# A change to a kernel

A Trainium2 kernel in raw Bass. Each change is traced through the code before it is run; then its result is given, and at the end why.

## The inputs

The reference program's inputs, by name, type and shape:

~~~text
x: float32 [6250, 32]
src: int32 [200000]
dst: int32 [200000]
edge_attr_3: float32 [200000, 3]
edge_weight1: float32 [200000, 1]
L0_gnn_stn1_w: float32 [125, 1, 64]
L0_gnn_stn1_b: float32 [64]
L0_gnn_stn2_w: float32 [125, 64, 64]
L0_gnn_stn2_b: float32 [64]
L0_gnn_stn3_w: float32 [64, 64]
L0_gnn_stn3_b: float32 [64]
L0_gnn_stn4_w: float32 [64, 3]
L0_gnn_stn4_b: float32 [3]
L0_gnn_conv_w: float32 [125, 32, 32]
L0_gnn_conv_b: float32 [32]
L1_gnn_W1: float32 [96, 32]
L1_gnn_b1: float32 [32]
L1_gnn_W2: float32 [32, 32]
L1_gnn_b2: float32 [32]
L1_gnn_W3: float32 [32, 32]
L1_gnn_b3: float32 [32]
L1_gnn_W4: float32 [32, 32]
L1_gnn_b4: float32 [32]
~~~

## The kernel

This version passes the check below. Parts that the changes do not touch are left out, as marked.

~~~python
from contextlib import ExitStack
import numpy as np
import concourse.bass as bass
from concourse import mybir
F32 = mybir.dt.float32
F16 = mybir.dt.float16
BF16 = mybir.dt.bfloat16
I32 = mybir.dt.int32
U32 = mybir.dt.uint32
ALU = mybir.AluOpType
ACT = mybir.ActivationFunctionType
AX = mybir.AxisListType.X
PE, DVE, ACTE, POOL = (mybir.EngineType.PE, mybir.EngineType.DVE, mybir.EngineType.Activation,
                       mybir.EngineType.Pool)
ds = bass.ds
P = 128
N, F, H = 6250, 32, 64
# ... lines 18 to 35 stand in the diff
NQ = -(-NT // P)
NCOL = max(NQ, 4)
GSLOT = 16
GT = P // GSLOT
HI = N // 64 + 1
PAD_NODE = HI * 64 - 1
NCK = -(-(-(-(E + GSLOT * N) // GSLOT)) // (2 * P)) * 2
NTS = NCK * CH
# ... lines 44 to 47 left out
RANKS = NSB * BLOCK_E
NPAIRS = NCK // 2
# ... lines 50 to 56 stand in the diff
assert (STEPS - EARLY) // DEEP == NCK // DEEP and NCK % DEEP == 0
FAR = 6.5e7
ROWS, COLS = HI + NA, 64 + ND1
assert ROWS <= P
# ... lines 61 to 72 left out
    def __init__(self, eng, sem, base=0, turns=None):
        self.eng, self.sem, self.base, self.n, self.turns = eng, sem, base, 0, turns
    def add(self, ins):
        ins.then_inc(self.sem, 1)
        self.n += 1
# ... lines 78 to 81 left out
    def do(self, ins):
        self.add(ins)
        self.wait()
def load_values(nc, engine, ap, most):
    _, values = nc.values_load_multi_w_load_instructions(
        ap, engines=(engine,), min_val=0, max_val=most,
        skip_runtime_bounds_check_because="the tables are clamped where they are made")
    return values
# ... lines 90 to 111 left out
def program(nc, x, src, dst, attr, wt, stn1_w, stn1_b, stn2_w, stn2_b, stn3_w, stn3_b, stn4_w,
            stn4_b, conv_w, conv_b, W1, b1, W2, b2, W3, b3, W4, b4, out):
    root = ExitStack()
    with root:
        g = Program(nc=nc)
        def sb(name, shape, dt=F32, ctx=root):
            return ctx.enter_context(nc.sbuf_tensor(name, shape, dt))
        used = []
        def sem(name):
            used.append(nc.alloc_semaphore(name=name))
            return used[-1]
# ... lines 123 to 128 left out
        g.sb, g.sem = sb, sem
        g.spare = sb("spare", [1, 2 * DEEP])
        def open_sent(pool, sent, at=0):
# ... lines 132 to 135 left out
        g.ranked = nc.dram_tensor("edges_by_rank", (RANKS + GSLOT, ROW_W), F32).ap()
        g.dst_idx = nc.dram_tensor("dst_by_rank", (NSB, P, CH), U32).ap()
        g.near_ranked = nc.dram_tensor("near_by_rank", (RANKS, H + F), F32).ap()
        g.local_rows = nc.dram_tensor("local_rows", (2, NQ * P, P), F16).ap()
# ... lines 140 to 146 stand in the diff
        g.h1_rows = nc.dram_tensor("h1_rows", (NBLK * P, H + F), F32).ap()
        g.near_h = nc.dram_tensor("near_h", (P * NTS, F), F32).ap()
        g.dst_rows = nc.dram_tensor("dst_rows", (NTS, P), F16).ap()
        g.t_rows = nc.dram_tensor("t_rows", (NBLK * P, 4), F32).ap()
        g.iota = sb("iota", [P, DST_SB], I32)
        g.iota16 = sb("iota16", [P, DST_SB], F16)
        g.iotaf = sb("iotaf", [P, DST_SB])
        g.nodecol_i = sb("nodecol_i", [P, NCOL], I32)
        g.nodecol = sb("nodecol", [P, NCOL])
        g.ident = sb("ident", [P, P])
        g.before = sb("before", [P, P], F16)
# ... lines 158 to 172 left out
        g.edges = sb("slot_edges", [P, NTS + 2 * CH, ROW_W], F32)
# ... lines 174 to 188 left out
            end_first_layer(g, c1, conv_b)
        recycle()
# ... lines 191 to 197 stand in the diff
                second_layer(g, c1, W1, b1, W2, b2, W3, b3, W4, b4, out)
def sort_edges(g, c, x, src, dst, attr, wt):
    nc, sem = g.nc, g.sem
    sb = lambda n, s, d=F32: g.sb(n, s, d, c)
# ... lines 202 to 209 left out
    acc = c.enter_context(nc.psum_tensor("acc_s", [P, 2, 512], F32))
    ptr = c.enter_context(nc.psum_tensor("ptr_s", [P, 2, 512], F32))
    pg = c.enter_context(nc.psum_tensor("pg_s", [P, 2, 2, 512], F32))
    HALF = STEP // 2
# ... lines 214 to 216 left out
        for hot, first, n, of in ((hot_row, 0, HI, hi16), (hot_row, HI, NA, sa16), (hot_col, 0, 64, lo),
                                  (hot_col, 64, ND1, sd16)):
# ... lines 219 to 223 left out
        for q, (bank, at) in enumerate(cells):
# ... lines 225 to 229 left out
    src_i, dst_i, tmp_i = (sbl(n, [P, ET], I32) for n in ("src_i", "dst_i", "tmp_i"))
# ... lines 231 to 238 left out
    s_hot, s_free, s_cells, s_rows = sem("s_hot_sa"), sem("s_hot_sa_free"), sem("s_cells"), sem("s_row_of_edge")
# ... lines 240 to 242 left out
    with nc.Block() as block:
        @block.sync
        def _(sp):
# ... lines 246 to 252 left out
            for buf, rows, done in ((attr_in[:, :, :], attr, s_attr), (wt_in[:, :].unsqueeze(2), wt, s_wt)):
                sp.dma_start(buf[0:FULL_E],
                             rows[0:FULL_E * ET, :].rearrange("(p t) k -> p t k", p=FULL_E)).then_inc(done, 16)
                if REST_E:
                    sp.dma_start(buf[FULL_E:FULL_E + 1, 0:REST_E],
                                 rows[FULL_E * ET:E, :].unsqueeze(0)).then_inc(done, 16)
# ... lines 259 to 276 left out
        def _(pool):
            pool.iota(g.iota[:, :], [[1, DST_SB]], 0, 0).then_inc(s_id, 1)
# ... lines 279 to 289 left out
            pool.tensor_copy(row_of[:, :, 3], dst_i[:, :]).then_inc(s_rows, 1)
        @block.scalar
        def _(act):
            act.wait_ge(s_wt, PARTS * 16)
            act.activation(edge[:, :, 2], wt_in[:, :], ACT.Copy).then_inc(s_copied, 1)
        @block.vector
# ... lines 296 to 302 stand in the diff
            dve.sem_inc(s_zeroed, 1)
            dve.wait_ge(s_id, 2)
            st.add(dve.tensor_copy(g.iota16[:, :], g.iota[:, :]))
            st.add(dve.tensor_copy(g.nodecol[:, :], g.nodecol_i[:, :]))
# ... lines 307 to 337 left out
            with dve.Fori(0, STEPS // 2) as i:
                for half in range(2):
                    k = i * 2 + half
                    dve.wait_ge(s_free, k + 1)
                    bucket_cells(dve, k, half).then_inc(s_hot, 1)
        @block.tensor
        def _(pe):
# ... lines 345 to 349 left out
            with pe.Fori(0, STEPS // 2) as i:
                for half in range(2):
                    pe.wait_ge(s_hot, i * 2 + half + 1)
                    count_up(pe, half).then_inc(s_free, 1)
    tab = ExitStack()
    sbt = lambda n, s, d=F32: g.sb(n, s, d, tab)
# ... lines 356 to 360 left out
    first = sbt("first_group", [HI, 64])
    first_u = sbt("first_group_u", [HI, 64], U32)
    cum_e, first_e, info = sbt("cum_edges", [HI, 64]), sbt("first_rank", [HI, 64]), sbt("info_s", [HI, 64, INFO_W])
    higher = sbt("higher", [HI, 3])
    tot_b, start_b = sbt("tot_b", [NA, STEP, ND1]), sbt("start_b", [NA, STEP, COLS])
    tot_all, start_all = sbt("tot_all", [ROWS, STEP, ND1]), sbt("start_all", [HI, STEP, COLS])
    tiles, tiles_i = sbt("bucket_tiles", [NA, ND]), sbt("bucket_tiles_i", [NA, ND], I32)
# ... lines 368 to 374 stand in the diff
    s_deg, s_scat, s_tick0, s_put = sem("s_degrees"), sem("s_group_node_sent"), sem("s_pool_turns_sb"), sem("s_degrees_put")
    s_init, s_ends, s_ends_in, s_tab, s_tab_in = (sem(n) for n in ("s_starts_in", "s_bucket_ends", "s_bucket_ends_in",
# ... lines 377 to 379 left out
    with nc.Block() as block:
# ... lines 381 to 393 left out
        def _(dve):
# ... lines 395 to 454 left out
            for q in range(NQ):
                st.add(dve.tensor_scalar(hit[:, 0:NBUCK], ends[:, :], g.nodecol[:, q:q + 1], None,
                                         ALU.is_le, ALU.add, accum_out=count_b[:, q:q + 1]))
                st.do(dve.tensor_scalar(hit[:, NBUCK:NBUCK + NA], ends[:, ND - 1:NBUCK:ND], g.nodecol[:, q:q + 1],
# ... lines 459 to 467 stand in the diff
            for m in range(2 * NTR):
                n = min(P, ET - m // 2 * P)
                act.wait_ge(s_tr, m + 1)
                if m >= 4:
                    act.wait_ge(s_out[m % 4], m // 4 * 16)
                act.activation(rows16[0:n, m % 4, :], ptr[0:n, m % 2, 0:P], ACT.Copy).then_inc(s_tr16, 1)
            act.wait_ge(s_var, 1)
            act.activation(g.std[:, :], g.var[:, :], ACT.Sqrt).then_inc(s_std, 1)
# ... lines 476 to 499 left out
        def _(sp):
# ... lines 501 to 504 left out
            sp.dma_start(g.bucket_ends.rearrange("(a d) -> a d", d=ND), cum_b[:, :]).then_inc(s_ends_in, 16)
# ... lines 506 to 512 left out
                             rows16[0:n, m % 4, :]).then_inc(s_out[m % 4], 16)
            for m in range(4):
# ... lines 515 to 521 stand in the diff
            sp.wait_ge(s_nodes, 32)
    tab.close()
    loads.close()
    idx_b = sb("bucket_idx", [P, ET], U32)
    rows = sb("hi_rows_in", [P, 2, 2, STEP * P], F16)
    rows_both, turned = sb("rows_both", [P, 2, STEP * P], F16), sb("hot_turned", [P, 2, STEP * P])
    same, same_b = sb("same_hi", [P, 2, STEP, P], F16), sb("same_a", [P, 2, STEP, P], F16)
    table = sb("start_table", [P, 2, 2, HALF * COLS])
# ... lines 530 to 535 left out
    s_row, s_row_free = [sem(f"s_hi_rows{h}") for h in range(2)], sem("s_hi_rows_free")
    s_turned = sem("s_hots_turned")
    s_hots, s_table, s_cnt, s_gat = (sem(n) for n in ("s_hots_s", "s_start_table", "s_counted", "s_places"))
    s_chosen, s_idx, s_idx_b = sem("s_chosen"), sem("s_slot_idx"), sem("s_bucket_idx")
    s_stage, s_sent = sem("s_slot_stage"), [sem(f"s_slots_sent{r}") for r in range(DEEP)]
    s_dve3, s_tick, s_idx_out = sem("s_dve_sc"), sem("s_pool_turns_sc"), sem("s_bucket_idx_out")
    LOOP = STEPS // DEEP
# ... lines 543 to 548 left out
    with nc.Block() as block:
        @block.sync
        def _(sp):
            sp.dma_start(g.h1_rows.rearrange("(b p) f -> p b f", p=P)[:, :, H:H + F], g.h[:, :, :]).then_inc(s_h_put, 16)
            with sp.Fori(0, STEPS // 2) as i:
                for half in range(2):
                    k = i * 2 + half
                    sp.wait_ge(s_row_free, k + 1)
                    for kind in range(2):
                        sp.dma_start(rows[:, half, kind, :],
                                     g.hi_rows[kind:kind + 1, ds(k * STEP, STEP), :].rearrange("o t e -> o (t e)")
                                     .to_broadcast([P, STEP * P])).then_inc(s_row[half], 16)
# ... lines 561 to 569 left out
        def _(dve):
# ... lines 571 to 615 left out
            def step(i, r, follows):
# ... lines 617 to 674 left out
    nc, sem = g.nc, g.sem
    sb = lambda n, s, d=F32: g.sb(n, s, d, c)
    blocks = [(b * P, min(P, NCK - b * P)) for b in range(-(-NCK // P))]
# ... lines 678 to 681 left out
    highest, earlier = sb("highest", [1, INFO_W, NB * P]), sb("earlier", [1, INFO_W, COL])
# ... lines 683 to 697 left out
        def _(sp):
            for b, (c0, n) in enumerate(blocks):
                sp.dma_start(info_in[0:n, b, :, :].rearrange("c j w -> c (j w)"),
                             g.group_info[c0 * P:(c0 + n) * P, :].rearrange("(c j) w -> c (j w)", j=P)).then_inc(s_in, 16)
            with nc.allow_non_contiguous_dma(reason="one value for a node"):
                sp.dma_start(g.rdeg[:, :], g.degrees.rearrange("(b p) o -> p (b o)", p=P)).then_inc(s_in, 16)
# ... lines 704 to 839 left out
        sb = lambda n, s, d=F32: g.sb(f"{tag}_{n}", s, d, c)
        self.rows, self.idx = sb("send_rows", [P, DEEP, STEP, EDGE_W]), sb("send_idx", [P, DEEP, STEP], U32)
        self.s_in = [g.sem(f"s_{tag}_send_rows_in{r}") for r in range(DEEP)]
        self.s_sent = [g.sem(f"s_{tag}_edges_sent{r}") for r in range(DEEP)]
        self.s_tick = g.sem(f"s_{tag}_pool_turns_send")
# ... lines 845 to 847 left out
    (block,) = load_values(g.nc, DVE, g.base[0:1, ds(k, 1)], NBLK - 2)
    at = total[:, :, :].rearrange("p b f -> p (b f)")[:, ds(block * width, 2 * width)]
    return dve.tensor_tensor(at, at, part, ALU.add)
def first_conv(g, c, stn1_w, stn1_b):
    nc, sem = g.nc, g.sem
    sb = lambda n, s, d=F32: g.sb(n, s, d, c)
# ... lines 854 to 868 left out
    low = sbl("member_low", [P, 32])
    sums = sbl("group_sums", [P, 2, H])
    hot = sbl("node_hot", [P, 2, 2 * P])
# ... lines 872 to 876 left out
    s_basis, s_prod, s_planes, s_weighed = (sem(n) for n in (
        "s_basis", "s_group_products", "s_group_planes", "s_groups_weighed"))
    s_out, s_hot, s_node, s_added = (sem(n) for n in ("s_group_sums_out", "s_node_hot", "s_node_sums", "s_nodes_added"))
    s_pe_turn = sem("s_pe_turns_weigh")
    LOOP = NCK // 2
    def all_chunks(eng, chunk):
        for half in range(2):
# ... lines 884 to 979 left out
                def node_hot(k, half):
                    dve.wait_ge(s_node, k + 1)
                    dve.tensor_scalar(hot[:, half, :], g.iotaf[:, 0:2 * P], g.node_in[:, ds(k, 1)], None,
                                      ALU.is_equal).then_inc(s_hot, 1)
                def add(k, half):
                    dve.wait_ge(s_node, k + 3)
                    dve.wait_ge(s_added, k + 1)
                    add_nodes(dve, g, pn[:, half, 0:2 * H], total, k, H).then_inc(s_added, 1)
# ... lines 988 to 1080 left out
                def chunk(i, half, made, left):
                    k = i * 2 + half
                    if left >= 1 or half == 0:
                        products(k + 1, 1 - half)
                    weigh(k, half)
                    if made >= 1:
                        node_sums(k - 1, 1 - half, made >= 2)
# ... lines 1088 to 1092 left out
    dst_i, part_i, low = sb("slot_dst", [P, NTS], I32), sb("slot_dst_part", [P, NTS], I32), sb("slot_dst_low", [P, NTS])
    rows16 = sb("rows16_dst", [P, 4, P], F16)
    s_low, s_turn, s_turn16, s_out_rows = sem("s_dst_low"), sem("s_dst_turned"), sem("s_dst_rows16"), [
        sem(f"s_dst_rows_out{n}") for n in range(4)]
# ... lines 1097 to 1102 left out
            def _(pe):
                pe.wait_ge(s_low, 1)
                for m in range(NTR):
                    n = min(P, NTS - m * P)
                    if m >= 2:
                        pe.wait_ge(s_turn16, m - 1)
                    pe.transpose(pd[0:n, m % 2, 0:P], low[:, m * P:m * P + n], g.ident[:, :]).then_inc(s_turn, 1)
            @block.scalar
            def _(act):
                act.wait_ge(s_min, 1)
                act.activation(e1[:, :, :], e1[:, :, :], ACT.Exp).then_inc(s_exp, 1)
                for m in range(NTR):
                    n = min(P, NTS - m * P)
                    act.wait_ge(s_turn, m + 1)
                    if m >= 4:
                        act.wait_ge(s_out_rows[m % 4], m // 4 * 16)
                    act.activation(rows16[0:n, m % 4, :], pd[0:n, m % 2, 0:P], ACT.Copy).then_inc(s_turn16, 1)
# ... lines 1120 to 1148 left out
def second_conv(g, c, w_dram):
    nc, sem = g.nc, g.sem
    sb = lambda n, s, d=F32: g.sb(f"c2_{n}", s, d, c)
# ... lines 1152 to 1154 left out
    HALF = CH // 2
    ROUNDS, TR = 4, CH // 4
    LOOP = NCK // 2
# ... lines 1158 to 1162 left out
    side, real = sb("side", [P, 2]), sb("real", [P, HALF, 2])
# ... lines 1164 to 1172 left out
    TURNS = EARLY // DEEP
    READY = NSB // 2
    hot = sb("node_hot", [P, 2 * P])
# ... lines 1176 to 1178 left out
    s_idx, s_tick, s_pe_turn = [sm(f"idx{b}") for b in range(2)], sm("turns"), sm("pe_turns")
    s_basis, s_outer, s_kept, s_used = sm("basis"), sm("outer"), sm("outer_kept"), sm("outer_used")
    s_turned, s_fold, s_y = sm("out_turned"), sm("out_folded"), sm("y")
    s_hot, s_node, s_added = sm("node_hot"), sm("node_sums"), sm("nodes_added")
    pa = c.enter_context(nc.psum_tensor("c2_pa", [P, 4, 512], F32))
    py = c.enter_context(nc.psum_tensor("c2_py", [P, 512], F32))
# ... lines 1185 to 1190 left out
        for half in range(2):
# ... lines 1192 to 1195 left out
        for half in range(2):
# ... lines 1197 to 1339 left out
            def add(k):
                dve.wait_ge(s_node, k + 1)
                dve.wait_ge(s_added, k + 1)
                add_nodes(dve, g, pn[:, 0:2 * width], total, k, width).then_inc(s_added, 1)
# ... lines 1344 to 1447 left out
    nc, sem = g.nc, g.sem
    sb = lambda n, s, d=F32: g.sb(n, s, d, c)
# ... lines 1450 to 1455 left out
            def _(sp):
                sp.dma_start(b2v[:, :], stn2_b.rearrange("(o f) -> o f", o=1).to_broadcast([P, H])).then_inc(s_b, 16)
# ... lines 1458 to 1469 left out
            def _(act):
                act.wait_ge(s_min, 1)
                act.activation(e2[:, :, :], e2[:, :, :], ACT.Exp).then_inc(s_exp, 1)
# ... lines 1473 to 1476 left out
    t, rest = sb("t", [P, NBLK, 4]), sb("t_rest", [P, 2, HB, 3])
# ... lines 1478 to 1486 left out
            def _(sp):
                with nc.allow_non_contiguous_dma(reason="a bias column"):
                    sp.dma_start(b3[:, :], stn3_b.rearrange("(f o) -> f o", o=1)).then_inc(s_w, 16)
                sp.dma_start(w3[:, :], stn3_w).then_inc(s_w, 16)
                sp.dma_start(w4[:, :], stn4_w).then_inc(s_w, 16)
                sp.dma_start(b4[:, :], stn4_b.rearrange("(o f) -> o f", o=1).to_broadcast([P, 3])).then_inc(s_w, 16)
                sp.wait_ge(s_ht, 1)
                sp.dma_start(g.t_rows.rearrange("(b p) w -> p b w", p=P), t[:, :, :]).then_inc(s_put, 16)
                sp.wait_ge(s_put, 16)
# ... lines 1496 to 1549 left out
def third_conv(g, c, x, w_dram):
    nc, sem = g.nc, g.sem
    sb = lambda n, s, d=F32: g.sb(f"c3_{n}", s, d, c)
    sm = lambda n: sem(f"s_c3_{n}")
    KP = P // F
    HALF = CH // 2
    ROUNDS, TR = 4, CH // 4
    LOOP = NCK // 2
# ... lines 1558 to 1565 left out
    side, real = sb("side", [P, 2]), sb("real", [P, HALF, 2])
# ... lines 1567 to 1571 left out
    hot = sb("node_hot", [P, 2 * P])
    own_idx = sb("own_idx", [P, DEEP], U32)
    own, own_wide, own_pos = sb("own_shift", [P, 2, 4]), sb("own_wide", [P, CH, 3]), sb("own_pos", [P, CH, 3])
    in_tile, of_group = sb("in_tile", [P, CH]), sb("of_group", [P, P])
    rows = sb("dst_rows_in", [P, 2, CH * P], F16)
# ... lines 1577 to 1581 left out
    s_back, s_row, s_own = ([sm(f"{n}{h}") for h in range(2)] for n in ("near_in", "dst_rows", "own_shifts_sent"))
    s_own_idx = sm("own_idx")
    s_tick, s_pe_turn = sm("turns"), sm("pe_turns")
    s_basis, s_outer, s_kept, s_used = sm("basis"), sm("outer"), sm("outer_kept"), sm("outer_used")
    s_turned, s_fold, s_y = sm("out_turned"), sm("out_folded"), sm("y")
    s_hot, s_node, s_added = sm("node_hot"), sm("node_sums"), sm("nodes_added")
# ... lines 1588 to 1591 left out
    py = c.enter_context(nc.psum_tensor("c3_py", [P, 512], F32))
# ... lines 1593 to 1600 left out
        for half in range(2):
# ... lines 1602 to 1610 left out
    with nc.Block() as block:
# ... lines 1612 to 1756 left out
            def add(k):
                dve.wait_ge(s_node, k + 1)
                dve.wait_ge(s_added, k + 1)
                add_nodes(dve, g, pn, total, k, F).then_inc(s_added, 1)
# ... lines 1761 to 1847 left out
        def _(pe):
# ... lines 1849 to 1910 left out
            def chunk(i, half, first, left):
# ... lines 1912 to 1934 left out
    nc, sem = g.nc, g.sem
    sb = lambda n, s, d=F32: g.sb(n, s, d, c)
# ... lines 1937 to 1941 left out
        def _(sp):
            sp.dma_start(bv[:, :], conv_b.rearrange("(o f) -> o f", o=1).to_broadcast([P, F])).then_inc(s_b, 16)
# ... lines 1944 to 1957 left out
        def _(act):
            act.wait_ge(s_var, 1)
            act.activation(g.std[:, :], g.var[:, :], ACT.Sqrt).then_inc(s_std, 1)
def bucket_rows(g, c):
    nc, sem = g.nc, g.sem
    rows16 = g.sb("rows16", [P, 2, P], F16, c)
    rest = g.sb("h_rest", [P, NBLK, F], F32, c)
    ptr = c.enter_context(nc.psum_tensor("ptr", [P, 2, 512], F32))
    s_edges, s_tr, s_tr16, s_rows_out = sem("s_edges_b"), sem("s_transposed"), sem("s_rows16"), sem("s_rows_out")
    s_dve, s_table = sem("s_dve_parts"), sem("s_tile_blocks_read")
# ... lines 1968 to 1974 stand in the diff
                n = min(P, NT - q * P)
                sp.wait_ge(s_tr16, m + 1)
                sp.dma_start(g.local_rows[kind, q * P:q * P + n, :], rows16[0:n, m % 2, :]).then_inc(s_rows_out, 16)
                sp.wait_ge(s_rows_out, (m + 1) * 16)
            sp.wait_ge(s_table, 16)
        @block.vector
        def _(dve):
            st = Steps(dve, s_dve)
            split_parts(dve, st, [g.hparts[:, :, k, :] for k in range(3)], g.h[:, :, :], rest[:, :, :])
        @block.scalar
        def _(act):
            for m in range(2 * NQ):
                n = min(P, NT - m // 2 * P)
                act.wait_ge(s_tr, m + 1)
                if m >= 2:
                    act.wait_ge(s_rows_out, (m - 1) * 16)
                act.activation(rows16[0:n, m % 2, :], ptr[0:n, m % 2, 0:P], ACT.Copy).then_inc(s_tr16, 1)
        @block.tensor
        def _(pe):
            pe.wait_ge(s_edges, 16)
            for m in range(2 * NQ):
                q, kind = m // 2, m % 2
                n = min(P, NT - q * P)
                if m >= 2:
                    pe.wait_ge(s_tr16, m - 1)
                pe.transpose(ptr[0:n, m % 2, 0:P], g.edges[:, q * P:q * P + n, kind], g.ident[:, :]).then_inc(s_tr, 1)
# ... lines 2001 to 2004 left out
    st.do(dve.scalar_tensor_tensor(z, z, 0.0, e, ALU.max, ALU.add))
# ... lines 2006 to 2017 stand in the diff
    s_w = sem("s_mlp_w")
    W_LOADS = sum(copies + P // F for _, _, _, copies in layers)
# ... lines 2020 to 2147 stand in the diff
                def equal(half, j, squares):
# ... lines 2149 to 2256 stand in the diff
        with nc.Block() as block:
            @block.vector
            def _(dve):
                dve.memset(cat[:, NBS:NBLK, F:2 * F], 0.0)
                dve.tensor_copy(cat[:, :, 0:F], acc[:, MI:MO].rearrange("p (b f) -> p b f", f=F))
                dve.tensor_copy(cat[:, 0:NBS, F:2 * F], acc[:, MO:MO + NBS * F].rearrange("p (b f) -> p b f", f=F))
                dve.tensor_copy(cat[:, :, 2 * F:3 * F], g.h[:, :, :]).then_inc(s_cat, 1)
                dve.wait_ge(s_cat, 1)
    NG = NBLK // 4
    STACK = P // F
# ... lines 2267 to 2278 left out
    with nc.Block() as block:
        @block.sync
        def _(sp):
            stores = 0
            for s in range(SUPERS):
                sp.wait_ge(s_res, s + 1)
                first, end = s * 4 * STACK, min((s + 1) * 4 * STACK, FULL_BLK)
                if first < end:
                    sp.dma_start(out[first * P:end * P, :].rearrange("(b p) f -> p b f", p=P),
                                 res[:, first:end, :]).then_inc(s_out, 16)
# ... lines 2289 to 2350 left out
        def _(dve):
            def add_up(s):
                dve.wait_ge(s_back, s + 1)
                first, n = s * 4 * STACK, stacked(s)
                blocks = slice(first, first + 4 * n)
                as_rows = lambda t: t[:, blocks, :].rearrange("p (r b) f -> p r b f", b=4)
                dve.tensor_tensor(as_rows(res), as_rows(g.x),
                                  pb[:, s % 2, :].rearrange("p (b r f) -> p r b f", b=4, f=F)[:, 0:n, :, :],
                                  ALU.add).then_inc(s_res, 1)
# ... lines 2360 to 2385 left out
~~~

## The check

Each version is built for the chip and then run in the instruction-level simulator with its race detector on. The run must end, and the outputs must be finite and agree with the reference within bounds. A version can fail by a data race, a semaphore race, a deadlock, NaN or inf, wrong values, a read of memory that it has not written, or a refusal by the build. The simulator fills memory that was never written with NaN and refuses most reads of bytes that still belong to an earlier tile. The race detector takes semaphore waits and drains, with what follows from them, as order. Queue order serves between TensorE's matmuls and transposes, except in the row-tile case below; on another engine it does not order a compute instruction's write after an earlier compute instruction's read, whatever the distance. It also counts as data races, when nothing orders them, two engines on one PSUM bank and 32-partition quadrant, reads included; two matmuls from different row tiles of one tiling mode into one bank and quadrant; and two Pool instructions in which different Q7 cores both read or both write the same 16 partitions, the cores being counted from each operand's start partition. A wait on an engine's compute instruction covers its earlier compute instructions. Most reads of SBUF or PSUM bytes last written under another tensor's name are refused, padding included.

## Change 1, to the kernel above

~~~diff
--- before.py
+++ after.py
@@ -18,18 +18,17 @@
 E = 200000
 ET = -(-E // (P * 32)) * 32
 FULL_E, REST_E = E // ET, E % ET
-SRC_SB, DST_SB = 256, 512
-SRC_SHIFT, DST_SHIFT = 8, 9
+SRC_SB, DST_SB = 256, 256
+SRC_SHIFT, DST_SHIFT = 8, 8
 NA, ND = -(-N // SRC_SB), -(-N // DST_SB)
 NBUCK = NA * ND
-NBLK = ND * DST_SB // P
+NBLK = -(-ND * DST_SB // (4 * P)) * 4
 FULL_BLK, REST = N // P, N % P
 KS, K3 = 5, 125
 CH = 16
 def chunks_for(buckets):
     tiles = (E + (P - 1) * buckets) // P
-    step = 2 * CH
-    return -(-tiles // step) * 2
+    return -(-tiles // CH)
 NCHK_B = chunks_for(NBUCK)
 NT = NCHK_B * CH
 EDGE_W = 3
@@ -50,7 +49,7 @@
 BLANK_E = RANKS + GSLOT - E
 STEP = 8
 DEEP = 4
-ND1 = ND + 1
+ND1 = NBLK * P // DST_SB + 1
 HB = NBLK // 2
 STEPS = ET // STEP
 EARLY = STEPS // DEEP // 4 * DEEP
@@ -140,7 +139,7 @@
         g.edge_rows = nc.dram_tensor("edge_rows", (P * ET, EDGE_W), F32).ap()
         g.edge_idx = nc.dram_tensor("edge_idx", (P * ET,), U32).ap()
         g.bucket_ends = nc.dram_tensor("bucket_ends", (NBUCK,), F32).ap()
-        g.tab_b = nc.dram_tensor("tab_b", (NQ * P,), I32).ap()
+        g.tab_b = nc.dram_tensor("tab_b", (NQ * P, 2), I32).ap()
         g.hi_rows = nc.dram_tensor("hi_rows", (2, ET, P), F16).ap()
         g.degrees = nc.dram_tensor("degrees", (NBLK * P, 1), F32).ap()
         g.group_info = nc.dram_tensor("group_info", (NCK * P, INFO_W), F32).ap()
@@ -191,7 +190,7 @@
         with ExitStack() as c:
             g.hparts = sb("hparts", [P, NBLK, 3, F], BF16, c)
             g.edges = sb("edges", [P, NT, EDGE_W], F32, c)
-            g.table_b = sb("table_b", [1, NQ * P], I32, c)
+            g.table_b = sb("table_b", [1, NQ * P, 2], I32, c)
             with ExitStack() as c1:
                 bucket_rows(g, c1)
             with ExitStack() as c1:
@@ -296,7 +295,7 @@
         def _(dve):
             st = Steps(dve, s_dve)
             st.add(dve.memset(src_i[:, :], PAD_NODE))
-            st.add(dve.memset(dst_i[:, :], ND * DST_SB))
+            st.add(dve.memset(dst_i[:, :], NBLK * P))
             st.add(dve.memset(attr_in[:, :, :], 0.0))
             st.add(dve.memset(wt_in[:, :], 0.0))
             st.do(dve.memset(g.x[:, :, :], 0.0))
@@ -368,7 +367,7 @@
     cum_b = sbt("row_ends", [NA, ND])
     ends, hit = sbt("all_ends", [P, NBUCK]), sbt("past_end", [P, NBUCK + NA])
     count_b, count_a = sbt("count_b", [P, NQ]), sbt("count_a", [P, NQ])
-    block_of = sbt("block_of_tile", [P, NQ], I32)
+    block_of = sbt("block_of_tile", [P, NQ, 2], I32)
     ln = NormBuffers(mean=g.mean, var=g.var, std=g.std, sq=sbt("ln_sq", [P, NBLK, F]))
     s_dve2, s_node, s_tot, s_pre, s_first = (sem(n) for n in ("s_dve_sb", "s_node_i", "s_row_totals", "s_row_starts",
                                                               "s_first_group"))
@@ -459,9 +458,10 @@
                                         None, ALU.is_le, ALU.add, accum_out=count_a[:, q:q + 1]))
             st.add(dve.tensor_scalar(count_b[:, :], count_b[:, :], float(NBUCK - 1), None, ALU.min))
             st.do(dve.tensor_scalar(count_a[:, :], count_a[:, :], float(NA - 1), None, ALU.min))
-            st.do(dve.scalar_tensor_tensor(count_b[:, :], count_a[:, :], float(16 - ND), count_b[:, :],
+            st.do(dve.scalar_tensor_tensor(count_b[:, :], count_a[:, :], float(-ND), count_b[:, :],
                                            ALU.mult, ALU.add))
-            st.do(dve.tensor_copy(block_of[:, :], count_b[:, :]))
+            st.add(dve.tensor_scalar(block_of[:, :, 0], count_b[:, :], float(DST_SB // P * F), None, ALU.mult))
+            st.do(dve.tensor_scalar(block_of[:, :, 1], count_a[:, :], float(SRC_SB // P * F), None, ALU.mult))
             dve.sem_inc(s_tab, 1)
         @block.scalar
         def _(act):
@@ -515,7 +515,7 @@
                 sp.wait_ge(s_out[m], -(-(2 * NTR - m) // 4) * 16)
             sp.wait_ge(s_tab, 1)
             with nc.allow_non_contiguous_dma(reason="small tables"):
-                sp.dma_start(g.tab_b.rearrange("(q p) -> p q", p=P), block_of[:, :]).then_inc(s_tab_in, 16)
+                sp.dma_start(g.tab_b.rearrange("(q p) k -> p q k", p=P), block_of[:, :, :]).then_inc(s_tab_in, 16)
             sp.wait_ge(s_tab_in, 16)
             sp.wait_ge(s_put, 16)
             sp.wait_ge(s_edge_out, 16)
@@ -1968,7 +1968,7 @@
     with nc.Block() as block:
         @block.sync
         def _(sp):
-            sp.dma_start(g.table_b[0:1, :], g.tab_b.rearrange("(o n) -> o n", o=1)).then_inc(s_table, 16)
+            sp.dma_start(g.table_b[0:1, :, :], g.tab_b.unsqueeze(0)).then_inc(s_table, 16)
             sp.dma_start(g.edges[:, :, :], g.edges_b.rearrange("(p t) w -> p t w", p=P)).then_inc(s_edges, 16)
             for m in range(2 * NQ):
                 q, kind = m // 2, m % 2
@@ -2006,12 +2006,15 @@
 def second_layer(g, c, W1, b1, W2, b2, W3, b3, W4, b4, out):
     nc, sem = g.nc, g.sem
     sb = lambda n, s, d=F32: g.sb(n, s, d, c)
-    NJD, NJS = DST_SB // P, SRC_SB // P
+    NJ = DST_SB // P
+    assert SRC_SB == DST_SB
     SH = CH // 2
-    LOOP = NT // SH // 2
-    NBS = NA * NJS
-    G = 4
-    AHEAD = 3
+    NC = NT // SH
+    TURNS = NC // 2
+    NBS = NA * NJ
+    Q = SH // 2
+    WIDE = NJ * F
+    assert NC % 2 == 0
     layers = [(W1, b1, 3 * F, 1), (W2, b2, F, P // F), (W3, b3, F, P // F), (W4, b4, F, P // F)]
     ws = [sb(f"mlp_w{n}", [k * copies, F]) for n, (_, _, k, copies) in enumerate(layers)]
     bs = [sb(f"mlp_b{n}", [P, 1]) for n in range(4)]
@@ -2020,128 +2023,110 @@
     with ExitStack() as c_ps:
         bufs = ExitStack()
         sb1 = lambda n, s, d=F32: g.sb(n, s, d, bufs)
-        NG_CH, NPAIR = SH // G, SH // 2
-        assert NJS == NG_CH and NJD == NPAIR
         rows = sb1("rows3", [P, 2, 2, SH * P], F16)
-        hot_d = sb1("hot_d3", [P, 2, NJD, SH * P], BF16)
-        hot_s = sb1("hot_s3", [P, 2, NJS, SH * P], BF16)
-        hot_e = sb1("hot_e3", [P, 2, G, DST_SB + SRC_SB], BF16)
-        got = sb1("got3", [P, 2, G, 2 * F])
-        prod, rest = sb1("msg3", [P, 2, G, 2 * F]), sb1("msg_rest3", [P, 2, G, 2 * F])
-        low = sb1("msg_low3", [P, 2, G, 2 * F], BF16)
+        hot_d = sb1("hot_d3", [P, 2, NJ, SH * P], BF16)
+        hot_s = sb1("hot_s3", [P, 2, NJ, SH * P], BF16)
+        hot_e = sb1("hot_e3", [P, 2, SH, 2, DST_SB], BF16)
+        prod, rest = sb1("msg3", [P, 2, SH, 2 * F]), sb1("msg_rest3", [P, 2, SH, 2 * F])
+        low = sb1("msg_low3", [P, 2, SH, 2 * F], BF16)
         upper = lambda t: t.bitcast(BF16).rearrange("p b g (f h) -> p b g f h", h=2)[:, :, :, :, 1]
         acc = c_ps.enter_context(nc.psum_tensor("acc_mi_mo", [P, 7 * 512], F32))
-        own_d = sb1("own_d3", [P, 2, G, NJD * 3 * F], BF16)
-        own_s = sb1("own_s3", [P, 2, G, NJS * 3 * F], BF16)
-        minus = sb1("minus_node3", [P, NJS])
-        s_own, s_own_d = sem("s_own_s_blocks3"), [sem(f"s_own_d_blocks3{b}") for b in range(2)]
-        s_minus, s_square, s_hot_s = sem("s_minus_node3"), sem("s_square3"), sem("s_hot_s3")
+        own_d = sb1("own_d3", [P, 2, SH, NJ * 3 * F], BF16)
+        own_s = sb1("own_s3", [P, 2, SH, NJ * 3 * F], BF16)
+        minus = sb1("minus_node3", [P, NJ])
         pg = c_ps.enter_context(nc.psum_tensor("pg3", [P, 512], F32))
+        assert SH * 2 * F == 512
         hparts = g.hparts[:, :, :, :].rearrange("p b k f -> p (b k f)")
-        MI = P
-        MO = MI + NBLK * F
-        s_row, s_row_free = [sem(f"s_rows3{h}") for h in range(2)], sem("s_rows3_free")
-        s_hot, s_gat, s_read = sem("s_hot3"), sem("s_gathered3"), sem("s_gathered3_read")
-        s_hote, s_used = sem("s_hot_e3"), sem("s_msg3_used")
-        s_prod, s_rest = sem("s_msg3_times_weight"), sem("s_msg3_rest")
-        s_low, s_tick = sem("s_msg3_low"), sem("s_pool_turns3")
+        MI, MO = 0, NBLK * F
+        s_row = [sem(f"s_rows3{h}") for h in range(2)]
+        s_minus, s_square, s_source = sem("s_minus_node3"), sem("s_square3"), sem("s_source_hots_and_blocks3")
+        s_hot, s_own_d = sem("s_target_hots3"), [sem(f"s_target_blocks3{h}") for h in range(2)]
+        s_gat, s_read, s_used = sem("s_gathered3"), sem("s_gathered3_read"), sem("s_msg3_used")
+        s_prod, s_rest, s_low = sem("s_msg3_times_weight"), sem("s_msg3_rest"), sem("s_hot_e_and_msg3_parts")
         with nc.Block() as block:
             @block.sync
             def _(sp):
-                def bring_rows(k, half):
+                def bring_rows(i, half):
                     for kind in range(2):
                         sp.dma_start(rows[:, half, kind, :],
-                                     g.local_rows[kind:kind + 1, ds(k * SH, SH), :].rearrange("o t e -> o (t e)")
-                                     .to_broadcast([P, SH * P])).then_inc(s_row[half], 16)
-                def bring_blocks(n, b):
-                    both = load_values(nc, mybir.EngineType.SP, g.table_b[0:1, ds(n * G, G)], NA * 16 - 1)
-                    for q in range(G):
-                        d = nc.s_assert_within(both[q] & 15, min_val=0, max_val=ND - 1,
-                                               skip_runtime_bounds_check_because="the table's blocks are clamped")
-                        sp.dma_start(own_d[:, b, q, :],
-                                     hparts[:, ds(d * (NJD * 3 * F), NJD * 3 * F)]).then_inc(s_own_d[b], 16)
-                def two_chunks(i, more):
-                    for half in range(2):
-                        k = i * 2 + half
-                        if more:
-                            sp.wait_ge(s_row_free, k + 1)
-                            sp.wait_ge(s_hot_s, k + 1)
-                            bring_rows(k + 2, half)
-                        for gr in range(NG_CH):
-                            n = k * NG_CH + gr
-                            if more or half == 0 or gr < NG_CH - 1:
-                                sp.wait_ge(s_gat, n * 2 + 2)
-                                bring_blocks(n + 1, 1 - gr % 2)
+                                     g.local_rows[kind:kind + 1, ds(i * (2 * SH) + half * SH, SH), :]
+                                     .rearrange("o t e -> o (t e)").to_broadcast([P, SH * P])).then_inc(s_row[half], 16)
+                def bring_blocks(i, half):
+                    cols = load_values(nc, mybir.EngineType.SP, g.table_b[0:1, ds(i * (2 * SH) + half * SH, SH), 0],
+                                       (ND - 1) * WIDE)
+                    for q in range(SH):
+                        sp.dma_start(own_d[:, half, q, :],
+                                     hparts[:, ds(cols[q] * 3, 3 * WIDE)]).then_inc(s_own_d[half], 16)
                 for half in range(2):
-                    bring_rows(half, half)
-                bring_blocks(0, 0)
+                    bring_rows(0, half)
+                    bring_blocks(0, half)
                 for n, (w, b, k, copies) in enumerate(layers):
                     for r in range(copies):
                         sp.dma_start(ws[n][r * k:(r + 1) * k, :], w).then_inc(s_w, 16)
                     with nc.allow_non_contiguous_dma(reason="a bias column"):
                         for r in range(P // F):
                             sp.dma_start(bs[n][r * F:(r + 1) * F, :], b.rearrange("(f o) -> f o", o=1)).then_inc(s_w, 16)
-                with sp.Fori(0, LOOP - 1) as i:
-                    two_chunks(i, True)
-                two_chunks(LOOP - 1, False)
+                with sp.Fori(0, TURNS - 1) as i:
+                    for half in range(2):
+                        sp.wait_ge(s_hot, i * 2 + (half + 1))
+                        sp.wait_ge(s_source, i * 2 + (half + 1))
+                        bring_rows(i + 1, half)
+                        sp.wait_ge(s_gat, i * 4 + (half + 1) * 2)
+                        bring_blocks(i + 1, half)
             @block.vector
             def _(dve):
-                dve.tensor_scalar(minus[:, :], g.nodecol[:, 0:NJS], -1.0, None, ALU.mult).then_inc(s_minus, 1)
-                dve.sem_inc(s_prod, 2)
-                def node_hot(half, n):
-                    return dve.tensor_scalar(hot_d[:, half, n, :], rows[:, half, 1, :], g.nodecol[:, n:n + 1],
+                dve.tensor_scalar(minus[:, :], g.nodecol[:, 0:NJ], -1.0, None, ALU.mult).then_inc(s_minus, 1)
+                def node_hot(half, j):
+                    return dve.tensor_scalar(hot_d[:, half, j, :], rows[:, half, 1, :], g.nodecol[:, j:j + 1],
                                              None, ALU.is_equal)
+                def edge_hots(i, half, q):
+                    for side, column in ((0, 1), (1, 0)):
+                        dve.tensor_scalar(hot_e[:, half, q, side, :], g.iota16[:, :],
+                                          g.edges[:, ds(i * (2 * SH) + (half * SH + q), 1), column:column + 1]
+                                          .rearrange("p a b -> p (a b)"), None, ALU.is_equal)
+                def times_weight(i, half, h):
+                    dve.wait_ge(s_gat, i * 4 + (half * 2 + h + 1))
+                    dve.tensor_tensor(prod[:, half, h * Q:(h + 1) * Q, :],
+                                      pg[:, h * Q * 2 * F:(h + 1) * Q * 2 * F].rearrange("p (t f) -> p t f", t=Q),
+                                      g.edges[:, ds(i * (2 * SH) + (half * SH + h * Q), Q), 2].unsqueeze(2)
+                                      .to_broadcast([P, Q, 2 * F]), ALU.mult).then_inc(s_read, 1)
+                def split_rest(i, half):
+                    dve.wait_ge(s_read, i * 4 + (half * 2 + 2))
+                    dve.tensor_tensor(rest[:, half, :, :], prod[:, half, :, :], upper(prod)[:, half, :, :],
+                                      ALU.subtract).then_inc(s_rest, 1)
+                def split_low(i, half):
+                    dve.wait_ge(s_rest, i * 2 + (half + 1))
+                    dve.tensor_tensor(low[:, half, :, :], rest[:, half, :, :], upper(rest)[:, half, :, :],
+                                      ALU.subtract).then_inc(s_low, 1)
+                def chunk(i, half, first, follows):
+                    if not first:
+                        dve.wait_ge(s_used, i * 2 + (half - 1))
+                    times_weight(i, half, 0)
+                    for q in range(6):
+                        edge_hots(i, half, q)
+                    if follows:
+                        dve.wait_ge(s_row[1 - half], i * 32 + (half + 1) * 32)
+                        for j in range(NJ):
+                            hot = node_hot(1 - half, j)
+                        hot.then_inc(s_hot, 1)
+                    times_weight(i, half, 1)
+                    edge_hots(i, half, 6)
+                    split_rest(i, half)
+                    edge_hots(i, half, 7)
+                    split_low(i, half)
                 dve.wait_ge(s_row[0], 32)
-                for n in range(NJD):
-                    last = node_hot(0, n)
-                last.then_inc(s_hot, 1)
-                dve.wait_ge(s_hot, 1)
-                dve.sem_inc(s_row_free, 1)
-                def two_chunks(i, more):
-                    for half in range(2):
-                        k = i * 2 + half
-                        follows = half == 0 or more
-                        if follows:
-                            dve.wait_ge(s_row[1 - half], (i + 1 + half) * 32)
-                            dve.wait_ge(s_gat, k * NPAIR + 2)
-                        for pair in range(NPAIR):
-                            gr = pair // 2
-                            n = k * NG_CH + gr
-                            if follows and pair < NPAIR - 1:
-                                for m in ((0, 1), (2,), (3,))[pair]:
-                                    last = node_hot(1 - half, m)
-                                if pair == NPAIR - 2:
-                                    last.then_inc(s_hot, 1)
-                            dve.wait_ge(s_gat, k * NPAIR + pair + 3)
-                            if pair % 2 == 0:
-                                dve.wait_ge(s_prod, n + 1)
-                            dve.tensor_reduce(got[:, gr % 2, pair % 2 * 2:pair % 2 * 2 + 2, :]
-                                              .rearrange("p t (s f) -> p (t s) f", s=2),
-                                              pg[:, 0:12 * F].rearrange("p (t k f) -> p t f k", k=3, f=F),
-                                              AX, ALU.add).then_inc(s_read, 1)
-                            if pair % 2 == 0:
-                                dve.wait_ge(s_used, n + 1)
-                            for q in range(pair % 2 * 2, pair % 2 * 2 + 2):
-                                t = k * SH + gr * G + q
-                                dve.tensor_scalar(hot_e[:, gr % 2, q, 0:DST_SB], g.iota16[:, :],
-                                                  g.edges[:, ds(t, 1), 1:2].rearrange("p a b -> p (a b)"), None, ALU.is_equal)
-                                last = dve.tensor_scalar(hot_e[:, gr % 2, q, DST_SB:], g.iota16[:, 0:SRC_SB],
-                                                         g.edges[:, ds(t, 1), 0:1].rearrange("p a b -> p (a b)"), None, ALU.is_equal)
-                            last.then_inc(s_hote, 1)
-                        if follows:
-                            dve.wait_ge(s_hot, k + 2)
-                            dve.sem_inc(s_row_free, 1)
-                with dve.Fori(0, LOOP - 1) as i:
-                    two_chunks(i, True)
-                two_chunks(LOOP - 1, False)
+                for j in range(NJ):
+                    hot = node_hot(0, j)
+                hot.then_inc(s_hot, 1)
+                chunk(0, 0, True, True)
+                chunk(0, 1, True, True)
+                with dve.Fori(1, TURNS - 1) as i:
+                    chunk(i, 0, False, True)
+                    chunk(i, 1, False, True)
+                chunk(TURNS - 1, 0, False, True)
+                chunk(TURNS - 1, 1, False, False)
             @block.scalar
             def _(act):
-                def take_blocks(n, b):
-                    both = load_values(nc, ACTE, g.table_b[0:1, ds(n * G, G)], NA * 16 - 1)
-                    for q in range(G):
-                        a = both[q] >> 4
-                        last = act.activation(own_s[:, b, q, :], hparts[:, ds(a * (NJS * 3 * F), NJS * 3 * F)], ACT.Copy)
-                    last.then_inc(s_own, 1)
                 def square(half, j):
                     act.activation(hot_s[:, half, j, :], rows[:, half, 0, :], ACT.Square,
                                    bias=minus[:, j:j + 1]).then_inc(s_square, 1)
@@ -2149,108 +2134,75 @@
                     act.wait_ge(s_square, squares)
                     return act.activation(hot_s[:, half, j, :], hot_s[:, half, j, :], ACT.Relu, bias=g.onecol[:, :],
                                           scale=-1.0)
-                def two_chunks(i, more):
+                def sources(i, half):
+                    cols = load_values(nc, ACTE, g.table_b[0:1, ds(i * (2 * SH) + half * SH, SH), 1], (NA - 1) * WIDE)
+                    for j in range(NJ):
+                        square(half, j)
+                        for q in range(j * SH // NJ, (j + 1) * SH // NJ):
+                            act.activation(own_s[:, half, q, :], hparts[:, ds(cols[q] * 3, 3 * WIDE)], ACT.Copy)
+                        last = equal(half, j, i * (2 * NJ) + (half * NJ + j + 1))
+                    last.then_inc(s_source, 1)
+                act.wait_ge(s_minus, 1)
+                for half in range(2):
+                    act.wait_ge(s_row[half], 32)
+                    sources(0, half)
+                with act.Fori(1, TURNS) as i:
                     for half in range(2):
-                        follows = half == 0 or more
-                        for gr in range(NG_CH):
-                            n = i * (2 * NG_CH) + (half * NG_CH + gr)
-                            b = gr % 2
-                            act.wait_ge(s_gat, n * 2 + 2)
-                            if follows:
-                                act.wait_ge(s_row[1 - half], (i + 1 + half) * 32)
-                                square(1 - half, gr)
-                            take_blocks(n + 1, 1 - b)
-                            if follows:
-                                last = equal(1 - half, gr, n + (NG_CH + 1))
-                        if follows:
-                            last.then_inc(s_hot_s, 1)
-                act.wait_ge(s_minus, 1)
-                act.wait_ge(s_row[0], 32)
-                for j in range(NJS):
-                    square(0, j)
-                    last = equal(0, j, j + 1)
-                last.then_inc(s_hot_s, 1)
-                take_blocks(0, 0)
-                with act.Fori(0, LOOP - 1) as i:
-                    two_chunks(i, True)
-                two_chunks(LOOP - 1, False)
-            @block.gpsimd
-            def _(pool):
-                with pool.Fori(0, LOOP) as i:
-                    for half in range(2):
-                        for gr in range(NG_CH):
-                            n = i * (2 * NG_CH) + (half * NG_CH + gr)
-                            b = gr % 2
-                            pool.wait_ge(s_read, n * 2 + 3)
-                            pool.wait_ge(s_used, n + 1)
-                            pool.sem_inc(s_tick, 1)
-                            pool.tensor_tensor(prod[:, b, :, :], got[:, b, :, :],
-                                               g.edges[:, ds(i * (2 * SH) + (half * SH + gr * G), G), 2].unsqueeze(2)
-                                               .to_broadcast([P, G, 2 * F]), ALU.mult).then_inc(s_prod, 1)
-                            pool.wait_ge(s_prod, n + 3)
-                            pool.sem_inc(s_tick, 1)
-                            pool.tensor_tensor(rest[:, b, :, :], prod[:, b, :, :], upper(prod)[:, b, :, :],
-                                               ALU.subtract).then_inc(s_rest, 1)
-                            pool.wait_ge(s_rest, n + 1)
-                            pool.sem_inc(s_tick, 1)
-                            pool.tensor_tensor(low[:, b, :, :], rest[:, b, :, :], upper(rest)[:, b, :, :],
-                                               ALU.subtract).then_inc(s_low, 1)
+                        act.wait_ge(s_row[half], i * 32 + 32)
+                        act.wait_ge(s_gat, i * 4 + (half - 1) * 2)
+                        sources(i, half)
             @block.tensor
             def _(pe):
                 for b in range(7):
                     pe.matmul(acc[:, b * 512:(b + 1) * 512], g.ident[:, :], g.zero512[:, :], start=True, stop=True)
-                pe.sem_inc(s_used, 2)
-                pe.sem_inc(s_read, 1)
-                pe.sem_inc(s_gat, 2)
-                def gather(i, m):
-                    half, pair = m // NPAIR % 2, m % NPAIR
-                    if pair == 0:
-                        pe.wait_ge(s_hot, i * 2 + (m // NPAIR + 1))
-                        pe.wait_ge(s_hot_s, i * 2 + (m // NPAIR + 1))
-                    if m % 2 == 0:
-                        pe.wait_ge(s_own, i * (2 * NG_CH) + (m // 2 + 1))
-                        pe.wait_ge(s_own_d[m // 2 % 2], i * (NG_CH * 64) + (m // 4 + 1) * 64)
-                    pe.wait_ge(s_read, i * (2 * NPAIR) + (m + 1))
-                    for q in range(2):
-                        e = slice((pair * 2 + q) * P, (pair * 2 + q + 1) * P)
-                        for side, hot, nj, own in ((0, hot_s, NJS, own_s), (1, hot_d, NJD, own_d)):
-                            at = (q * 2 + side) * 3 * F
-                            for j in range(nj):
-                                last = pe.matmul(pg[:, at:at + 3 * F], hot[:, half, j, e],
-                                                 own[:, m // 2 % 2, m % 2 * 2 + q, j * 3 * F:(j + 1) * 3 * F],
-                                                 start=(j == 0), stop=(j == nj - 1))
+                def ready(i, half):
+                    pe.wait_ge(s_hot, i * 2 + (half + 1))
+                    pe.wait_ge(s_source, i * 2 + (half + 1))
+                    pe.wait_ge(s_own_d[half], i * (SH * 16) + SH * 16)
+                def gather(i, half, h, waits):
+                    if waits:
+                        pe.wait_ge(s_read, i * 4 + (half * 2 + h))
+                    for q in range(h * Q, (h + 1) * Q):
+                        for side, hot, own in ((0, hot_s, own_s), (1, hot_d, own_d)):
+                            at = (q * 2 + side) * F
+                            for n in range(NJ * 3):
+                                last = pe.matmul(pg[:, at:at + F], hot[:, half, n // 3, q * P:(q + 1) * P],
+                                                 own[:, half, q, n * F:(n + 1) * F],
+                                                 start=(n == 0), stop=(n == NJ * 3 - 1))
                     last.then_inc(s_gat, 1)
-                def add_up(i, m, both):
-                    pair = m % NPAIR
-                    b = pair // 2 % 2
-                    pe.wait_ge(s_hote, i * (2 * NPAIR) + (m + 1))
-                    if m % 2 == 0:
-                        pe.wait_ge(s_low, i * (2 * NG_CH) + (m // 2 + 1))
-                    for p in range(2):
-                        a, d = both[pair % 4 * 2 + p] >> 4, both[pair % 4 * 2 + p] & 15
-                        q = pair % 2 * 2 + p
-                        for side, nj, sb0, col, hot0 in ((0, NJD, d, MI, 0), (1, NJS, a, MO, DST_SB)):
-                            for j in range(nj):
+                def blocks_of(i, half):
+                    return load_values(nc, PE, g.table_b[0:1, ds(i * (2 * SH) + half * SH, SH), :]
+                                       .rearrange("o t k -> o (t k)"), max(ND, NA) * WIDE - WIDE)
+                def add_up(i, half, h, cols):
+                    for q in range(h * Q, (h + 1) * Q):
+                        for side, col in ((0, MI), (1, MO)):
+                            for j in range(NJ):
                                 for part in (upper(prod), upper(rest), low):
-                                    last = pe.matmul(
-                                        acc[:, ds(sb0 * (nj * F) + (j * F + col), F)],
-                                        hot_e[:, b, q, hot0 + j * P:hot0 + (j + 1) * P],
-                                        part[:, b, q, side * F:(side + 1) * F],
-                                        start=False, stop=True, skip_group_check=True)
-                    if m % 2:
+                                    last = pe.matmul(acc[:, ds(cols[q * 2 + side] + (col + j * F), F)],
+                                                     hot_e[:, half, q, side, j * P:(j + 1) * P],
+                                                     part[:, half, q, side * F:(side + 1) * F],
+                                                     start=False, stop=True, skip_group_check=True)
+                    if h:
                         last.then_inc(s_used, 1)
-                def two_chunks(i, more):
-                    for m in range(2 * NPAIR):
-                        if m + AHEAD < 2 * NPAIR or more:
-                            gather(i, m + AHEAD)
-                        if m % 4 == 0:
-                            both = load_values(nc, PE, g.table_b[0:1, ds(i * (2 * SH) + 2 * m, 8)], NA * 16 - 1)
-                        add_up(i, m, both)
-                for m in range(AHEAD):
-                    gather(0, m)
-                with pe.Fori(0, LOOP - 1) as i:
-                    two_chunks(i, True)
-                two_chunks(LOOP - 1, False)
+                def chunk(i, half, last):
+                    ready(i, half)
+                    cols = blocks_of(last, 1 - half)
+                    for h in range(2):
+                        gather(i, half, h, True)
+                        if h == 0:
+                            pe.wait_ge(s_low, i * 2 + half)
+                        add_up(last, 1 - half, h, cols)
+                ready(0, 0)
+                for h in range(2):
+                    gather(0, 0, h, h > 0)
+                chunk(0, 1, 0)
+                with pe.Fori(1, TURNS) as i:
+                    chunk(i, 0, i - 1)
+                    chunk(i, 1, i)
+                cols = blocks_of(TURNS - 1, 1)
+                pe.wait_ge(s_low, NC)
+                for h in range(2):
+                    add_up(TURNS - 1, 1, h, cols)
         bufs.close()
         cat = sb("cat", [P, NBLK, 3 * F])
         s_cat = sem("s_cat")
~~~

### Trace

1. Hunks in order.
 - Constants: DST_SB 512→256, DST_SHIFT 9→8, NBLK rounded to a multiple of 4, `chunks_for` rounds to one CH.
 - `ND1 = NBLK * P // DST_SB + 1`.
 - `tab_b`, `table_b`, `block_of` gain a last dim of 2; the two columns are premultiplied offsets. Their two DMAs change shape.
 - `memset(dst_i, NBLK * P)` is the new pad target.
 - `second_layer`: new shapes for hot_d, hot_e, prod, rest, low, own_d, own_s; `got` and the Pool block are gone; pg becomes one accumulated bank; MI is 0.
 - The SP, DVE, ACT and PE programs are rewritten around s_hot, s_source, s_own_d, s_gat, s_read, s_rest, s_low, s_used.

2. Constants. NA = ND = 25, NBUCK = 625. NBLK = ceil(6400/512)*4 = 52, the old 13*512/128. Tiles = 279375//128 = 2182, so NCHK_B = 137, NT = 2192, NQ = 18. NC = 274 is even and TURNS = 137. ND1 = 27, COLS = 91, HI = 98, ROWS = 123, inside the assert. The pad target is 6656, and 6656 >> 8 = 26, the last of 27 columns; column 25 stays empty. `table` rows are HALF*COLS = 364 floats, below 512. The sort's own use of columns ND to ND1 stands in lines left out, so whether any treats column ND alone as the pad column cannot be settled there.

3. iota shrinks to 256 columns. Printed users take `g.iotaf[:, 0:2 * P]` = 256 and the whole `g.iota16`, so they fit.

4. Block table. After the clamps count_b ≤ 624 and count_a ≤ 24; `float(-ND)` leaves d = bucket − 25a. Past the end, d = 24 and a = 24. Column 0 is 64d, column 1 is 64a, at most 1536. The inputs are finished by `st.do`; the second write is also a `do`, before `dve.sem_inc(s_tab, 1)`. The store `(q p) k -> p q k` has shape [128, 18, 2] on both sides; the load is [1, 2304, 2] on both. The load is waited on through `s_table`, then the Block ends. Reads reach tile 136*16+16 = 2192 of 2304.

5. Address ranges. `ds(cols[q]*3, 192)` ends at 4608+192 = 4800 of hparts' 52*96 = 4992. In acc, MO = 1664 and the last end is 1536+1664+32+32 = 3264 of 3584. Every output starts at a multiple of 32 and is 32 wide, so none crosses a 512-column bank. acc takes 7 banks, pg 1: eight in all. `cat` takes 1664 and 1600 columns, and the two blocks left over are memset.

6. Space. Loop buffers before: 61440 B plus minus. After: 3*8192 + 16384 + 2*4096 + 2048 + 2*6144 = 63488 B. edges grow by 3648 B, table_b by 10752 B, the iotas fall by 2560 B. The loop buffers, edges, table_b, hparts, the iotas, g.x and g.h are together near 135 KB, below 208 KiB; `slot_edges`, which stays allocated on root, and other buffers come on top.

7. Does accumulating six matmuls in pg keep the sums? `start=(n == 0)` clears bits over the whole bank. The Trainium skill's PSUM page says the clear leaves data alone, and harms only a group still open in that bank. Groups here run one after another, so finished columns keep their data. n = j*3+k matches the `(b k f)` layout of own and `n // 3` of hot.

8. Could PE write pg while DVE reads its other half? The PSUM page makes that a collision, whatever the columns. Gather number n waits `s_read >= n`, and `times_weight` number n waits `s_gat >= n + 1`. So gather 1 starts after read 0, gather 2 after read 1; the last, 547, after read 546. The two strictly alternate.

9. First trips. PE: gather(0,0,0), s_gat 1. DVE reads, s_read 1, writes six pairs of edge hots, waits s_row[1] 32, s_hot 2, then waits s_gat 2. PE's gather(0,0,1) needs s_read 1: met. chunk(0,1,0): `ready` needs s_hot 2, s_source 2, own_d[1] 128; gather waits s_read 2; then s_low ≥ 1. DVE gives s_low 1 at the end of chunk 0, before it waits s_gat 3 for chunk 1. PE adds chunk 0's first half, gathers with s_read 3, then s_used 1. DVE chunk 2 waits s_used 1. No cycle arises.

10. Middle, i = 50, half 0, c = 100. DVE waits s_used 99, the add of chunk 98, which PE issues inside chunk 99 after gather 199; that needs s_read 199, given in DVE chunk 99. Then PE waits s_low 100, finished before DVE begins c = 100. Last: s_hot totals 1+273 = 274, as `ready(136, 1)` asks; s_low ends at NC = 274.

11. Reuse of hot_d: node_hot for c+1 overwrites what gathers of c−1 read. `times_weight(i, half, 0)` has waited s_gat 2c+1, above the 2c those gathers make. hot_s and own_s: ACT waits `i*4 + (half-1)*2`, which equals (i−1)*4 + half*2 + 2, both gathers of the earlier turn. own_d: SP waits `i*4 + (half+1)*2`, again both gathers, and PE awaits all 128 increments. rows: SP waits both s_hot and s_source of that chunk, so neither reader remains and no later DMA can fill an s_row wait early.

12. Same-engine hazards on DVE. `split_rest` waits s_read 4i+2half+2, both products. `split_low` waits s_rest. prod's next write comes after that wait and s_used. Is rest's reuse ordered, when split_low reads it last? s_low goes to PE, PE's add gives s_used, and DVE waits it before chunk c+2: ordered. hot_e is covered by s_used for the reads, and the s_low wait covers the earlier writes. On ACT, `equal` waits the count i*4 + half*2 + j + 1 that its square makes.

13. Removed Pool block: its multiply and splits move to DVE, which may read PSUM. The product has one PSUM input and one SBUF input; outputs are SBUF. s_tick and the seeded `sem_inc` counts leave with it, and the new counts start at 0 as step 9 shows.

14. add_up: side 0 pairs the target hot (column 1) with offset 64d at MI and gathered source features; side 1 the reverse at MO. This keeps the former pairing. The zero matmuls set the bits of all seven banks, so `start=False` adds.

15. Builder questions: strided loads of 8 values and 16 live values on PE. The Trainium skill does not state a register count; the old body also loaded 8 packed values and derived 16 from them.

16. Nothing printed fails. The riskiest access is DVE's read of half of pg's only bank, closed by `pe.wait_ge(s_read, i * 4 + (half * 2 + h))`. What is left is the unseen sort code around the empty column 25 and the larger tile count. The forecast is a pass.

Verdict before the run: it passes the check (chance of passing: 77 in 100).

### Result

The version passed the check. It also gave the right result on a Trainium2 chip.

## Why change 1 passed

A near version failed with a data race:

~~~text
PsumBankConflict: PSUM bank conflict (core 0): DVE READ(pg3) and the earlier PE WRITE(pg3) both use PSUM bank 7, partitions 0-31, and nothing orders them: the earlier instruction is PE instruction #62171 and engine DVE is only synchronized with PE instructions through #62146.
Prior Instruction I-10506 :  PE Matmult out=[dt.float32@pg3_set+384:[[512, 128], [1, 32]]] in=[dt.bfloat16@own_s3_set+1152:[[3072, 128], [1, 32]], dt.bfloat16@hot_s3_set+768:[[4096, 128], [1, 128]]] start_tensor_calc=True stop_tensor_calc=False tile_size=(128, 128) tile_position=(0, 0) 
[cut]
~~~

From that version to this one:

~~~diff
--- before.py
+++ after.py
@@ -2162,5 +2162,5 @@
                 def gather(i, half, h, waits):
                     if waits:
-                        pe.wait_ge(s_read, i * 4 + (half * 2 + h - 1))
+                        pe.wait_ge(s_read, i * 4 + (half * 2 + h))
                     for q in range(h * Q, (h + 1) * Q):
                         for side, hot, own in ((0, hot_s, own_s), (1, hot_d, own_d)):
@@ -2195,5 +2195,5 @@
                 ready(0, 0)
                 for h in range(2):
-                    gather(0, 0, h, False)
+                    gather(0, 0, h, h > 0)
                 chunk(0, 1, 0)
                 with pe.Fori(1, TURNS) as i:
~~~

The place that could most easily break is `pg3`. It is a single bank holding both halves of a chunk: PE fills the halves in turn and DVE multiplies out of them. The PSUM skill page states the deciding rule: two engines may not touch one bank and quadrant at once, whatever the columns. The message applies it.

In this version gather n waits `pe.wait_ge(s_read, i * 4 + (half * 2 + h))`, which is n, and `times_weight` n waits for n+1 on `s_gat`. The two sides therefore alternate. The first gather needs no wait, and `h > 0` gives the second one its wait for read 0.

The near version had `h - 1` in the wait and `False` in the prologue. The message's write at `pg3_set+384` is q = 6, side 0, n = 0, the 25th of 48 matmuls in a second-half gather. Instruction #62171 minus #62146 is also 25, so DVE was ordered only through the gather just before. In `chunk`, 48 `add_up` matmuls lie between the two gathers. The pair is therefore likely the prologue's second gather against read 0, where `False` left no wait. By the code the `h - 1` wait would leave the same overlap in the loop; that was not run separately.

The trace in hindsight. The forecast was right, and step 8 decided it: it named the bank rule and showed strict alternation, the order whose loss the near version's message reports. Steps 9 and 10 add that the alternation does not deadlock. On recounting, the loop buffers (61440 and 63488 B), NT = 2192, the acc end at 3264, `s_hot` 274 and gather 547 all hold. The total "near 135 KB" in step 6 was not added up, and step 15 left PE's 16 live values to the builder. Step 2 left the sort's handling of empty column 25 to lines left out. The pass settles these for this input: the build accepted space and registers, and the outputs were right, on the chip too.

To carry over. When a change has TensorE fill the two halves of one PSUM bank in turn and another engine read them, number the fills and the reads and check that each fill waits for the read just before it, in the prologue as well as in the loop.
